# A change to a kernel

A Trainium2 kernel in raw Bass. Each change is traced through the code before it is run; then its result is given, and at the end why.

## The kernel

This version passes the check below. Parts that the changes do not touch are left out, as marked.

~~~python
import concourse.bass as bass
from concourse import mybir
from contextlib import ExitStack
class Chain:
    def __init__(self, engine, sem, base=0):
        self.engine, self.sem, self.base, self.n = engine, sem, base, 0
    def link(self, instruction):
        self.n += 1
        instruction.then_inc(self.sem, 1)
        self.engine.wait_ge(self.sem, self.base + self.n)
def reuse(engine, sem, n):
    if not (isinstance(n, int) and n == 0):
        engine.wait_ge(sem, n)
def loop_halves(engine, first, end, turn):
    rounds = (end - first) // 2
    with engine.Fori(0, rounds) as k:
        for u in (0, 1):
            turn(k * 2 + (first + u), (first + u) % 2, k + (first + u) // 2)
    for i in range(first + 2 * rounds, end):
        turn(i, i % 2, i // 2)
def gnn_kernel(nc, x, src, dst, edge, W1, b1, g1, be1, W2, b2, g2, be2, W3, b3, eps1, out):
# ... lines 22 to 26 left out
    AX = mybir.AxisListType.X
    ds = bass.ds
    P = 128
    NODES, D = x.shape
    EDGES = edge.shape[0]
    EPS = 1e-5
    TG = 5
    EG = TG * P
    S = 5
    G = EDGES // EG
    SB = G // S
    WIN = 48
    NW = -(-NODES // WIN)
    HC = TG * D
    NP = 125
# ... lines 42 to 44 left out
    PT = S * CT
    PIECES = NT // PT
    CHUNKS = NT // CT
    TABLE_POOL = 3 * NODES // 4
    assert EDGES == G * EG and G == SB * S and SB <= P and NODES == NP * NT and NT == PIECES * PT
    edge_v = edge.rearrange("(g p j) c -> g p j c", p=P, j=TG)
    src_v = src.rearrange("(sb n) -> sb n", sb=SB)
    dst_v = dst.rearrange("(sb n) -> sb n", sb=SB)
    first_v = dst.rearrange("(o g n) -> o g n", o=1, n=EG)[:, :, 0]
    x_v = x.rearrange("(p t) c -> p t c", p=NP)
    out_v = out.rearrange("(p t) c -> p (t c)", p=NP)
    h_dram = nc.dram_tensor("h_scratch", (G, P, HC), fp32, kind="Internal").ap()
    x1_dram = nc.dram_tensor("x1_scratch", (NODES, D), fp32, kind="Internal").ap()
    counts_dram = nc.dram_tensor("counts_scratch", (NODES,), fp32, kind="Internal").ap()
    shares_dram = nc.dram_tensor("shares_scratch", (NODES,), fp32, kind="Internal").ap()
    x1_v = x1_dram.rearrange("(p t) c -> p (t c)", p=NP)
    def col(v):
        return v.rearrange("(a b) -> a b", b=1)
    ctx = ExitStack()
    with ctx:
        def sb(where, name, shape, dt=fp32):
            return where.enter_context(nc.sbuf_tensor(name, shape, dt))
        in_use = []
        def sem(name):
            in_use.append(nc.alloc_semaphore(name))
            return in_use[-1]
        def sems(name):
            return [sem(f"{name}{s}") for s in range(S)]
        def clear_semaphores():
            nc.clear_and_free_semaphores(list(in_use))
            nc.all_engine_barrier()
            in_use.clear()
        steps = ctx.enter_context(nc.semaphore("steps"))
# ... lines 78 to 84 stand in the diff
        src_idx = sb(ctx, "src_idx", [P, (SB + 1) * S * TG], int32)
        rel5 = sb(ctx, "rel5", [P, G, TG])
        base_all = sb(ctx, "base_all", [P, G])
        base_row = sb(ctx, "base_row", [1, SB, 8], int32)
        idx_ring = sb(ctx, "idx_ring", [P, S, TG], int32)
        ident = sb(ctx, "ident", [P, P])
        halves = sb(ctx, "halves", [P, P])
        window = sb(ctx, "window", [P, WIN])
        flag = sb(ctx, "flag", [1, 1], int32)
        W1_sb = sb(ctx, "W1_sb", [2 * D, D])
        W2_sb = sb(ctx, "W2_sb", [2 * D, D])
        W3T = sb(ctx, "W3T", [2 * D, D])
        b1c = sb(ctx, "b1c", [P, 1])
        g1c = sb(ctx, "g1c", [P, 1])
        be1c = sb(ctx, "be1c", [P, 1])
        b2c = sb(ctx, "b2c", [D, 1])
        g2c = sb(ctx, "g2c", [D, 1])
        be2c = sb(ctx, "be2c", [D, 1])
        b3c = sb(ctx, "b3c", [D, 1])
        eps_c = sb(ctx, "eps_c", [P, 1])
        scale1 = sb(ctx, "scale1", [P, D])
        shift1 = sb(ctx, "shift1", [P, D])
        b1_row = sb(ctx, "b1_row", [P, D])
        scale2 = sb(ctx, "scale2", [D, 1])
        shift2 = sb(ctx, "shift2", [D, 1])
        epsP = sb(ctx, "epsP", [P, 1])
        PS = ctx.enter_context(nc.psum_tensor("PS", [P, 8, 512], fp32))
        def banks(first, n, parts, cols):
            return PS[0:parts, first:first + n, :].rearrange("p b c -> p (b c)")[:, 0:cols]
        x3 = x_nodes[:, :].rearrange("p (t c) -> p t c", c=D)
        table_t = table[:, 0:NODES].rearrange("f (p t) -> f t p", t=NT)
        idx_flat = idx_ring[:, :, :].rearrange("p s j -> p (s j)")
        window_regs = [nc.vector.alloc_register(f"window_reg{s}") for s in range(S)]
        def load_windows(dve, i):
            dve.load(window_regs, base_row[0:1, ds(i, 1), 0:S].rearrange("o a q -> o (a q)"))
        def windows_of_turn(dve):
            return [dve.snap(reg, min_val=0, max_val=NODES - 1) for reg in window_regs]
        def index_tiles(rows):
            return rows[:, :].bitcast(fp32).rearrange("sb (q p j) -> sb q j p", q=S, j=TG)
        def turn_indices(pe, n, q, tiles, put):
            for j in range(TG):
                to = banks(2 * (n % 2), 2, P, TG * P)[:, j * P:j * P + SB]
                last = nc.tensor.transpose(to, tiles[:, q, j, :], ident[0:SB, 0:SB])
            last.then_inc(put, 1)
        def take_indices(n, q, to):
            put = banks(2 * (n % 2), 2, P, TG * P).rearrange("p (j c) -> p j c", j=TG)
            return nc.vector.tensor_copy(to.rearrange("p (sb q j) -> p q j sb", q=S, j=TG)[:, q, :, :],
                                         put[:, :, 0:SB])
# ... lines 133 to 137 left out
        with ExitStack() as here:
            dst_rows = sb(here, "dst_rows", [SB, S * EG], int32)
            base_in = sb(here, "base_in", [1, G], int32)
            base_f = sb(here, "base_f", [1, G])
# ... lines 142 to 144 left out
            with ExitStack() as prep:
                src_rows = sb(prep, "src_rows", [SB, S * EG], int32)
                iota_i = sb(prep, "iota_i", [P, WIN], int32)
# ... lines 148 to 155 left out
                with nc.Block() as block:
# ... lines 157 to 173 left out
                    def _(pool):
# ... lines 175 to 186 left out
                        nc.gpsimd.tensor_copy(window[:, :], iota_i[:, :]).then_inc(s_const, 1)
# ... lines 188 to 197 left out
                    def _(dve):
# ... lines 199 to 204 left out
                        for q in range(S):
                            dve.wait_ge(pieces_put, q + 1)
                            take_indices(q, q, src_idx[:, 0:G * TG]).then_inc(pieces_taken, 1)
# ... lines 208 to 226 left out
            hot = sb(here, "hot_a", [P, S, TG, WIN], bf16)
# ... lines 228 to 237 left out
            hot_ready = sems("a_hot_ready")
            count_added = sem("count_added")
            e_loaded = sems("e_loaded")
            gathered = gathered_x
            rows_done = sems("rows_done")
# ... lines 243 to 245 left out
            h_ready = sems("h_ready")
            h_stored = sems("h_stored")
# ... lines 248 to 250 left out
            idx_ready = sems("idx_ready")
# ... lines 252 to 258 left out
            with nc.Block() as block:
                @block.sync
                def _(sp):
                    def turn(i):
                        for s in range(S):
                            reuse(sp, rows_done[s], i)
                            sp.dma_start(Z[:, s, :, D:2 * D], edge_v[i * S + s]).then_inc(e_loaded[s], 16)
# ... lines 266 to 270 left out
                def _(pool):
                    def turn(i):
                        for s in range(S):
                            reuse(pool, idx_ready[s], i)
                            reuse(pool, rows_done[s], i)
                            carry_wait(pool)
                            for j in range(TG):
                                nc.gpsimd.indirect_dma_start(
                                    out=Z[:, s, j, 0:D], out_offset=None, in_=x,
                                    in_offset=bass.IndirectOffsetOnAxis(ap=idx_ring[:, s, j:j + 1], axis=0)
                                ).then_inc(gathered[s], 16)
# ... lines 282 to 285 left out
                def _(pe):
# ... lines 287 to 292 left out
                    for c in range(0, G, 512):
                        n = min(512, G - c)
                        last = nc.tensor.matmul(PS[:, 4 + c // 512, 0:n], ones_row[:, :],
                                                base_f[0:1, c:c + n], start=True, stop=True)
                    last.then_inc(base_put, 1)
# ... lines 298 to 304 left out
                    def turn(i):
                        for s in range(S):
# ... lines 307 to 309 left out
                            pe.wait_ge(e_loaded[s], i * 16 + 16)
                            pe.wait_ge(gathered[s], i * (16 * TG) + 16 * TG)
                            for j in range(TG):
                                last = nc.tensor.transpose(banks(rows_at, 2, P, EG)[:, j * P:(j + 1) * P],
                                                           Z[:, s, j, :], ident[:, :])
                            last.then_inc(rows_done[s], 1)
# ... lines 316 to 318 left out
                            for half in (0, 1):
# ... lines 320 to 322 left out
                                last = nc.tensor.matmul(h[lo:lo + D, 2 * P:HC], W1_sb[:, :],
                                                        ZT[:, 4 * P + lo:4 * P + lo + D], start=True, stop=True)
                            pe.wait_ge(hot_ready[s], i + 1)
                            for j in range(TG):
                                last = nc.tensor.matmul(PS[0:D, 4 + s % 2, HC:HC + WIN], ones_bf[:, :], hot[:, s, j, :],
                                                        start=(j == 0), stop=(j == TG - 1))
                            last.then_inc(ht_put, 1)
# ... lines 330 to 335 left out
                            for j in range(TG):
                                for lo in (0, D):
                                    last = nc.tensor.matmul(PS[lo:lo + D, 6 + s % 2, j * D:(j + 1) * D],
                                                            ZT[:, j * P + lo:j * P + lo + D], W1_sb[:, :],
                                                            start=True, stop=True)
                            last.then_inc(h_put, 1)
# ... lines 342 to 344 left out
                    pe.wait_ge(count_added, G)
# ... lines 346 to 355 left out
                def _(act):
# ... lines 357 to 360 left out
                    def turn(i):
                        for s in range(S):
                            act.wait_ge(rows_done[s], i + 1)
                            reuse(act, h_put, i * S + s)
                            act.activation(ZT[:, :], banks(2 * (s % 2), 2, P, EG), ACT.Copy).then_inc(zt_taken, 1)
                            if s > 0:
                                store(i, s - 1)
                            elif not isinstance(i, int):
                                store(i - 1, S - 1)
# ... lines 370 to 375 left out
                    for s in range(S):
                        act.wait_ge(h_stored[s], 16 * SB)
                @block.vector
                def _(dve):
# ... lines 380 to 387 left out
                    for q in range(S):
                        dve.wait_ge(dst_put, q + 1)
                        take_indices(q, q, rel5[:, :, :].rearrange("p g j -> p (g j)")).then_inc(dst_taken, 1)
# ... lines 391 to 401 left out
                    nc.vector.tensor_tensor(bad[:, :], most[:, :], least[:, :], ALU.add).then_inc(bad_ready, 1)
                    for c in (0, D):
                        last = nc.vector.tensor_tensor(halves[:, c:c + D], ident[:, 0:D], ident[:, D:P], ALU.add)
# ... lines 405 to 412 left out
                    def turn(i):
                        load_windows(dve, i)
                        firsts = windows_of_turn(dve)
                        for s in range(S):
                            g = i * S + s
                            nc.vector.tensor_tensor(
                                hot[:, s, :, :], window[:, :].unsqueeze(1).to_broadcast([P, TG, WIN]),
                                rel5[:, ds(g, 1), :].rearrange("p a t -> p (a t)").unsqueeze(2)
                                .to_broadcast([P, TG, WIN]), ALU.is_equal).then_inc(hot_ready[s], 1)
                            dve.wait_ge(ht_put, g + 1)
                            nc.vector.bn_stats(stats[:, ds(i * (6 * S) + 6 * s, 6)],
                                               PS[:, 4 + s % 2, 0:HC]).then_inc(stats_done, 1)
# ... lines 425 to 454 left out
                    for n, one in enumerate((scale_col, shift_col)):
                        last = nc.vector.tensor_scalar(spread[:, n, :], ident[0:D, 0:D], one[0:D, :], None, ALU.mult)
# ... lines 457 to 461 left out
        def pass_b(here):
            h_turns = sb(here, "h_turns", [P, 2, S, HC])
            normed = sb(here, "normed", [P, 2, S * TG, D])
            hot = sb(here, "hot", [P, 2, S * TG, WIN])
            msg = sb(here, "msg", [P, S, TG, D])
# ... lines 467 to 470 left out
            hot_ready = sem("hot_ready")
            shifted = sem("shifted")
            msg_ready = sem("msg_ready")
            summed = sem("summed")
            added = sem("added")
# ... lines 476 to 479 left out
            with nc.Block() as block:
                @block.sync
                def _(sp):
                    def turn(i, half, n):
                        if not isinstance(i, int) or i >= 2:
                            sp.wait_ge(scaled, (i - 1) * len(SCALE_STEPS))
                        sp.dma_start(h_turns[:, half, :, :], h_dram[ds(i * S, S)].rearrange("g p c -> p g c")
                                     ).then_inc(h_loaded[half], 16)
# ... lines 488 to 492 left out
                    def turn(i, half, n):
                        for s in range(S):
                            pool.wait_ge(scaled, count_of(i, s, SCALE_STEPS))
                            rows = normed[:, half, tiles_of(s), :]
                            nc.gpsimd.tensor_tensor(rows, rows, shift1[:, :].unsqueeze(1).to_broadcast([P, TG, D]),
                                                    ALU.add).then_inc(shifted, 1)
# ... lines 499 to 502 left out
                    def turn(i, half, n):
                        for s in range(S):
                            act.wait_ge(shifted, i * S + s + 1)
                            if not isinstance(i, int) or i >= 1:
                                act.wait_ge(summed, i * S + (s + 1 - S))
                            act.activation(msg[:, s, :, :], normed[:, half, tiles_of(s), :], ACT.Silu
                                           ).then_inc(msg_ready, 1)
# ... lines 510 to 512 left out
                def _(pe):
                    def turn(i, half, n):
                        for s in range(S):
                            pe.wait_ge(hot_ready, count_of(i, s, HOT_STEPS))
                            pe.wait_ge(msg_ready, i * S + s + 1)
                            if not isinstance(i, int) or i >= 1:
                                pe.wait_ge(added, i * S + (s + 2 - S))
                            for j in range(TG):
                                last = nc.tensor.matmul(PS[D:P, s, 0:WIN], msg[:, s, j, :], hot[:, half, s * TG + j, :],
                                                        start=(j == 0), stop=(j == TG - 1))
                            last.then_inc(summed, 1)
# ... lines 524 to 526 left out
                def _(dve):
                    def one_hot(i, half, a, b):
                        nc.vector.tensor_tensor(
                            hot[:, half, a * TG:b * TG, :],
                            window[:, :].unsqueeze(1).to_broadcast([P, (b - a) * TG, WIN]),
                            rel5[:, ds(i * S + a, b - a), :].rearrange("p g t -> p (g t)").unsqueeze(2)
                            .to_broadcast([P, (b - a) * TG, WIN]), ALU.is_equal).then_inc(hot_ready, 1)
# ... lines 534 to 538 left out
                    def add(i, s, first):
                        dve.wait_ge(summed, i * S + s + 1)
                        dve.wait_ge(added, i * S + s + 1)
                        nc.vector.tensor_tensor(table[D:P, ds(first, WIN)], table[D:P, ds(first, WIN)],
                                                PS[D:P, s, 0:WIN], ALU.add).then_inc(added, 1)
                    def turn(i, half, n):
                        firsts = windows_of_turn(dve)
                        dve.wait_ge(h_loaded[half], n * 16 + 16)
                        for s, (a, b) in enumerate(SCALE_STEPS):
                            add(i - 1, s, firsts[s])
                            scale(half, a, b)
                        for s, (a, b) in enumerate(HOT_STEPS, len(SCALE_STEPS)):
                            if s == S - 1:
                                load_windows(dve, i)
                            add(i - 1, s, firsts[s])
                            one_hot(i, half, a, b)
# ... lines 555 to 574 left out
        with ExitStack() as here:
            h_slot = sb(here, "h_slot", [P, TG, D])
            msg = sb(here, "msg_g", [P, TG, 2 * D])
            hot = sb(here, "hot_g", [P, TG, WIN])
# ... lines 579 to 581 left out
            msg_ready = sem("gb_msg_ready")
            hot_ready = sem("gb_hot_ready")
            summed = sem("gb_summed")
            added = sem("gb_added")
# ... lines 586 to 588 left out
            with nc.Block() as block:
                @block.sync
                def _(sp):
                    with sp.If(sp.value_load(flag[0:1, 0:1], min_val=0, max_val=1) > 0):
                        with sp.Fori(0, G) as g:
                            sp.wait_ge(msg_ready, g + 1)
                            sp.dma_start(h_slot[:, :, :].rearrange("p t c -> p (t c)"), h_dram[g]).then_inc(h_in, 16)
                @block.scalar
                def _(act):
                    with act.If(act.value_load(flag[0:1, 0:1], min_val=0, max_val=1) > 0):
                        act.sem_inc(msg_ready, 1)
                        with act.Fori(0, G) as g:
                            act.wait_ge(normed, g + 1)
                            act.wait_ge(added, g * NW + 1)
                            act.activation(msg[:, :, D:2 * D], h_slot[:, :, :], ACT.Silu).then_inc(msg_ready, 1)
                @block.tensor
                def _(pe):
                    with pe.If(pe.value_load(flag[0:1, 0:1], min_val=0, max_val=1) > 0):
                        pe.wait_ge(ones_set, 1)
                        pe.sem_inc(summed, 1)
                        with pe.Fori(0, G) as g:
                            pe.wait_ge(msg_ready, g + 2)
                            carry_wait(pe)
                            with pe.Fori(0, NW) as w:
                                pe.wait_ge(hot_ready, g * NW + w + 1)
                                pe.wait_ge(added, g * NW + w + 1)
                                for j in range(TG):
                                    last = nc.tensor.matmul(PS[:, 1, 0:WIN], msg[:, j, :], hot[:, j, :],
                                                            start=(j == 0), stop=(j == TG - 1))
                                last.then_inc(summed, 1)
                @block.vector
                def _(dve):
                    with dve.If(dve.value_load(flag[0:1, 0:1], min_val=0, max_val=1) > 0):
                        nc.vector.memset(msg[:, :, 0:D], 1.0).then_inc(ones_set, 1)
                        dve.sem_inc(added, 1)
                        dve.sem_inc(moved_on, 1)
                        with dve.Fori(0, G) as g:
# ... lines 626 to 630 left out
                            nc.vector.tensor_tensor(
                                h_slot[:, :, :], h_slot[:, :, :],
                                shift1[:, :].unsqueeze(1).to_broadcast([P, TG, D]), ALU.add).then_inc(normed, 1)
# ... lines 634 to 637 left out
                            with dve.Fori(0, NW) as w:
                                dve.wait_ge(summed, g * NW + w + 1)
                                dve.wait_ge(moved_on, g * NW + w + 1)
                                nc.vector.tensor_tensor(
                                    hot[:, :, :], window[:, :].unsqueeze(1).to_broadcast([P, TG, WIN]),
                                    cur[:, 0, :].unsqueeze(2).to_broadcast([P, TG, WIN]),
                                    ALU.is_equal).then_inc(hot_ready, 1)
                                dve.wait_ge(hot_ready, g * NW + w + 1)
                                nc.vector.tensor_scalar(cur[:, 0, :], cur[:, 0, :], -float(WIN), None,
                                                        ALU.add).then_inc(moved_on, 1)
                                dve.wait_ge(summed, g * NW + w + 2)
                                dve.wait_ge(added, g * NW + w + 1)
                                nc.vector.tensor_tensor(table[:, ds(w * WIN, WIN)], table[:, ds(w * WIN, WIN)],
                                                        PS[:, 1, 0:WIN], ALU.add).then_inc(added, 1)
# ... lines 652 to 655 left out
        def norm_vector(dve, turned, sm, square, mean, var):
            def moment(i):
                dve.wait_ge(sm["squared"], i + 1)
                carry_wait(dve)
                nc.vector.reduce_sum(var[:, ds(i * PT, PT)], square[:, :, :], AX).then_inc(sm["var_ready"], 1)
            def turn(i):
# ... lines 662 to 664 left out
                nc.vector.tensor_tensor(z, z, banks(0, 3, NP, PT * D).rearrange("p (t c) -> p t c", c=D),
                                        ALU.add).then_inc(sm["z_ready"], 1)
# ... lines 667 to 681 left out
        def norm_act(act, sm, square, var, activations):
            def squares(i):
# ... lines 684 to 686 left out
                act.activation(square[:, :, :], x3[:, ds(i * PT, PT), :], ACT.Square).then_inc(sm["squared"], 1)
# ... lines 688 to 697 left out
        def norm_turn_back(pe, i, s, sm, act_ring, act_ready, act_turned):
# ... lines 699 to 702 left out
            for t in range(CT):
                n = s * CT + t
                last = nc.tensor.transpose(banks(0, 3, NP, PT * D)[:, n * D:(n + 1) * D],
                                           act_ring[:, s, t * NP:(t + 1) * NP], ident[0:D, 0:D])
            last.then_inc(act_turned[s], 1)
        clear_semaphores()
        with ExitStack() as here:
# ... lines 710 to 722 left out
            x_loaded = sems("x_loaded")
            x_turned = sems("x_turned")
# ... lines 725 to 732 left out
            xT_ready = sems("xT_ready")
# ... lines 734 to 740 left out
            act_ready = sems("act_ready")
            act_turned = sems("act_turned")
            norm_n = norm_sems("norm_n")
            x1_ready = sems("x1_ready")
            x1_stored = [sems("x1_stored_a"), sems("x1_stored_b")]
            x1_turned = sems("x1_turned")
            x1T_ready = sems("x1T_ready")
# ... lines 748 to 754 left out
            with nc.Block() as block:
                @block.sync
                def _(sp):
                    def turn(i):
                        for s in range(S):
                            reuse(sp, x_turned[s], i)
                            sp.dma_start(x_ring[:, s, :, :], x_v[:, ds((i * S + s) * CT, CT), :]
                                         ).then_inc(x_loaded[s], 16)
# ... lines 763 to 765 left out
                    def turn(i, half, n):
                        for s in range(S):
                            sp.wait_ge(x1_ready[s], i + 1)
                            sp.dma_start(x1_v[:, ds((i * S + s) * (CT * D), CT * D)],
                                         x1_tiles(half, s, 0, CT).rearrange("p t c -> p (t c)")
                                         ).then_inc(x1_stored[half][s], 16)
# ... lines 772 to 777 left out
                def _(pool):
                    pool.dma_start(counts_dram.rearrange("(o n) -> o n", o=1), table[0:1, 0:NODES]).then_inc(counts_out, 16)
# ... lines 780 to 794 left out
                def _(pe):
                    def turn(i):
                        for s in range(S):
                            pe.wait_ge(x_loaded[s], i * 16 + 16)
                            reuse(pe, xT_ready[s], i * 2)
                            carry_wait(pe)
                            for u in range(2):
                                last = nc.tensor.transpose(PS[:, s, u * NP:(u + 1) * NP],
                                                           x_ring[:, s, 2 * u:2 * u + 2, :].rearrange("p t c -> p (t c)"),
                                                           ident[0:NP, 0:NP])
                            last.then_inc(x_turned[s], 1)
# ... lines 806 to 812 left out
                    def turn(i):
                        for s in range(S):
                            if not isinstance(i, int):
                                pe.wait_ge(h2_ready, (i - 1) * S + s + 1)
                            nc.tensor.matmul(PS[0:D, s, 0:CN].rearrange("f (t p) -> f t p", t=CT),
                                             W2_sb[:, :], table_t[:, ds((i * S + s) * CT, CT), :],
                                             start=True, stop=True).then_inc(h2_put, 1)
# ... lines 820 to 823 left out
                    def turn(i):
                        for s in range(S):
                            norm_turn_back(pe, i, s, norm_n, act_ring, act_ready, act_turned)
# ... lines 827 to 830 left out
                    def turn(i, half, n):
                        for s in range(S):
                            pe.wait_ge(x1_ready[s], i + 1)
                            reuse(pe, x1T_ready[s], i * 2)
                            carry_wait(pe)
                            for u in range(2):
                                last = nc.tensor.transpose(PS[:, s, u * NP:(u + 1) * NP],
                                                           x1_tiles(half, s, 2 * u, 2 * u + 2)
                                                           .rearrange("p t c -> p (t c)"), ident[0:NP, 0:NP])
                            last.then_inc(x1_turned[s], 1)
# ... lines 841 to 843 left out
                def _(act):
                    act.wait_ge(counts_out, 16)
                    def turn(i):
                        for s in range(S):
                            act.wait_ge(x_turned[s], i + 1)
                            carry_wait(act)
                            for odd in range(2):
                                act.activation(x_rows(i, s, odd), x_put(s, odd), ACT.Copy).then_inc(xT_ready[s], 1)
# ... lines 852 to 854 left out
                    def turn(i):
                        for s in range(S):
                            act.wait_ge(h2_put, i * S + s + 1)
                            carry_wait(act)
                            act.activation(table_t[0:D, ds((i * S + s) * CT, CT), :],
                                           PS[0:D, s, 0:CN].rearrange("f (t p) -> f t p", t=CT),
                                           ACT.Identity, bias=b2c[:, :]).then_inc(h2_ready, 1)
                    turn(0)
                    with act.Fori(1, PIECES) as i:
# ... lines 864 to 867 left out
                    def silu(i):
                        for s in range(S):
                            reuse(act, act_turned[s], i)
                            carry_wait(act)
                            act.activation(act_ring[:, s, :].rearrange("f (t p) -> f t p", t=CT),
                                           table_t[0:D, ds((i * S + s) * CT, CT), :], ACT.Silu,
                                           bias=shift2[:, :], scale=scale2[:, :]).then_inc(act_ready[s], 1)
                    norm_act(act, norm_n, square, var_z, silu)
                    def turn(i):
                        for s in range(S):
                            act.wait_ge(x1_turned[s], i + 1)
                            carry_wait(act)
                            for odd in range(1 if s in ODD_BY_DVE else 2):
                                act.activation(x_rows(i, s, odd), x_put(s, odd), ACT.Identity,
                                               scale=eps1c[odd * D:(odd + 1) * D, :]).then_inc(x1T_ready[s], 1)
                    turn(0)
                    with act.Fori(1, PIECES) as i:
                        turn(i)
                @block.vector
                def _(dve):
                    chain = Chain(dve, count_chain)
                    nc.vector.tensor_scalar(eps1c[:, :], eps_c[:, :], 1.0, None, ALU.add)
# ... lines 890 to 892 left out
                    for n in range(3):
                        sums = table[D:P, n * QUARTER:(n + 1) * QUARTER]
                        dve.wait_ge(shares_in[n], 16)
                        nc.vector.tensor_tensor(sums, sums, shares[D:P, n, :], ALU.mult).then_inc(means_done, 1)
                    def turn(i):
                        for s in range(S):
                            k = i * S + s
                            dve.wait_ge(h2_ready, k + 1)
                            nc.vector.bn_stats(stats[:, ds(k * 6, 6)], table_t[0:D, ds(k * CT, CT), :]
                                               ).then_inc(h2_stats, 1)
                    turn(0)
                    with dve.Fori(1, PIECES) as i:
                        turn(i)
                    dve.wait_ge(h2_stats, CHUNKS)
                    nc.vector.bn_aggr(moments[:, :], stats[:, :]).then_inc(var2_in, 1)
                    dve.wait_ge(root2, 1)
                    chain = Chain(dve, n_chain)
                    chain.link(nc.vector.reciprocal(root[:, :], root[:, :]))
                    chain.link(nc.vector.tensor_tensor(scale2[:, :], root[:, :], g2c[:, :], ALU.mult))
                    chain.link(nc.vector.tensor_tensor(root[:, :], moments[:, 0:1], scale2[:, :], ALU.mult))
                    nc.vector.tensor_tensor(shift2[:, :], be2c[:, :], root[:, :], ALU.subtract).then_inc(bn2_ready, 1)
                    norm_vector(dve, act_turned, norm_n, square, mean_z, var_z)
                    def turn(i, half, n):
                        for s in range(S):
                            tiles = ds((i * S + s) * CT, CT)
                            if not isinstance(i, int) or i >= 2:
                                dve.wait_ge(x1_turned[s], i - 1)
                                dve.wait_ge(x1_stored[half][s], n * 16)
                            nc.vector.tensor_tensor(x1_tiles(half, s, 0, CT), x3[:, tiles, :],
                                                    var_z[:, tiles].unsqueeze(2).to_broadcast([NP, CT, D]),
                                                    ALU.mult).then_inc(x1_ready[s], 1)
                            if s - 2 in ODD_BY_DVE:
                                dve.wait_ge(x1_turned[s - 2], i + 1)
                                nc.vector.tensor_scalar(x_rows(i, s - 2, 1), x_put(s - 2, 1), eps1c[D:P, :], None,
                                                        ALU.mult).then_inc(x1T_ready[s - 2], 1)
                    turn(0, 0, 0)
                    turn(1, 1, 0)
# ... lines 930 to 1028 stand in the diff
            msg = sb(here, "msg_h", [P, TG, D])
            hot = sb(here, "hot_h", [P, TG, WIN])
            cur = sb(here, "cur_h", [P, 2, TG])
            e_in = sem("gc_e_in")
            idx_in = sem("gc_idx_in")
            rows_in = gathered_general
            sum_in = sem("gc_sum_in")
            msg_ready = sem("gc_msg_ready")
            hot_ready = sem("gc_hot_ready")
            summed = sem("gc_summed")
            added = sem("gc_added")
            moved_on = sem("gc_moved_on")
            gc_chain = sem("gc_chain")
            with nc.Block() as block:
                @block.sync
                def _(sp):
                    with sp.If(sp.value_load(flag[0:1, 0:1], min_val=0, max_val=1) > 0):
                        with sp.Fori(0, G) as g:
                            sp.wait_ge(msg_ready, g + 1)
                            sp.dma_start(E[:, :, :], edge_v[g]).then_inc(e_in, 16)
                @block.gpsimd
                def _(pool):
                    with pool.If(pool.value_load(flag[0:1, 0:1], min_val=0, max_val=1) > 0):
                        with pool.Fori(0, G) as g:
                            pool.wait_ge(idx_in, g + 1)
                            carry_wait(pool)
                            for j in range(TG):
                                nc.gpsimd.indirect_dma_start(
                                    out=X[:, j, :], out_offset=None, in_=x1_dram,
                                    in_offset=bass.IndirectOffsetOnAxis(ap=idx_ring[:, 0, j:j + 1], axis=0)
                                ).then_inc(rows_in, 16)
                @block.scalar
                def _(act):
                    with act.If(act.value_load(flag[0:1, 0:1], min_val=0, max_val=1) > 0):
                        act.sem_inc(msg_ready, 1)
                        with act.Fori(0, G) as g:
                            act.wait_ge(sum_in, g + 1)
                            act.wait_ge(added, g * NW + 1)
                            act.activation(msg[:, :, :], E[:, :, :], ACT.Relu).then_inc(msg_ready, 1)
                @block.tensor
                def _(pe):
                    with pe.If(pe.value_load(flag[0:1, 0:1], min_val=0, max_val=1) > 0):
                        pe.sem_inc(summed, 1)
                        with pe.Fori(0, G) as g:
                            pe.wait_ge(msg_ready, g + 2)
                            carry_wait(pe)
                            with pe.Fori(0, NW) as w:
                                pe.wait_ge(hot_ready, g * NW + w + 1)
                                pe.wait_ge(added, g * NW + w + 1)
                                for j in range(TG):
                                    last = nc.tensor.matmul(PS[D:P, 1, 0:WIN], msg[:, j, :], hot[:, j, :],
                                                            start=(j == 0), stop=(j == TG - 1))
                                last.then_inc(summed, 1)
                @block.vector
                def _(dve):
                    with dve.If(dve.value_load(flag[0:1, 0:1], min_val=0, max_val=1) > 0):
                        dve.sem_inc(added, 1)
                        dve.sem_inc(moved_on, 1)
                        with dve.Fori(0, G) as g:
                            nc.vector.tensor_copy(idx_ring[:, 0, :], src_idx[:, ds(g * TG, TG)]).then_inc(idx_in, 1)
                            dve.wait_ge(e_in, g * 16 + 16)
                            dve.wait_ge(rows_in, g * (16 * TG) + 16 * TG)
                            nc.vector.tensor_tensor(E[:, :, :], X[:, :, :], E[:, :, :], ALU.add).then_inc(sum_in, 1)
                            chain = Chain(dve, gc_chain, g * 6)
                            dve.wait_ge(moved_on, g * NW + 1)
                            outside(dve, chain, cur, rel5[:, ds(g, 1), :].rearrange("p a t -> p (a t)"),
                                    base_all[:, ds(g, 1)], P)
                            carry_wait(dve)
                            with dve.Fori(0, NW) as w:
                                dve.wait_ge(summed, g * NW + w + 1)
                                dve.wait_ge(moved_on, g * NW + w + 1)
                                nc.vector.tensor_tensor(
                                    hot[:, :, :], window[:, :].unsqueeze(1).to_broadcast([P, TG, WIN]),
                                    cur[:, 0, :].unsqueeze(2).to_broadcast([P, TG, WIN]),
                                    ALU.is_equal).then_inc(hot_ready, 1)
                                dve.wait_ge(hot_ready, g * NW + w + 1)
                                nc.vector.tensor_scalar(cur[:, 0, :], cur[:, 0, :], -float(WIN), None,
                                                        ALU.add).then_inc(moved_on, 1)
                                dve.wait_ge(summed, g * NW + w + 2)
                                dve.wait_ge(added, g * NW + w + 1)
                                nc.vector.tensor_tensor(table[D:P, ds(w * WIN, WIN)], table[D:P, ds(w * WIN, WIN)],
                                                        PS[D:P, 1, 0:WIN], ALU.add).then_inc(added, 1)
        clear_semaphores()
        with ExitStack() as here:
# ... lines 1113 to 1116 left out
            lin_put = sems("lin_put")
            act_ready = sems("o_act_ready")
            act_turned = sems("o_act_turned")
# ... lines 1120 to 1122 left out
            with nc.Block() as block:
                @block.sync
                def _(sp):
                    def turn(i):
                        sp.wait_ge(y_ready, i + 1)
                        sp.dma_start(out_v[:, ds(i * (PT * D), PT * D)],
                                     x_nodes[:, ds(i * (PT * D), PT * D)]).then_inc(y_stored, 16)
# ... lines 1130 to 1165 left out
                    def turn(i):
                        y = x3[:, ds(i * PT, PT), :]
                        nc.vector.tensor_tensor(y, y, var_z[:, ds(i * PT, PT)].unsqueeze(2).to_broadcast(wide_z),
                                                ALU.mult).then_inc(y_ready, 1)
# ... lines 1170 to 1191 left out
~~~

## The check

Each version is built for the chip and then run in the instruction-level simulator with its race detector on. The run must end, and the outputs must be finite and agree with the reference within bounds. A version can fail by a data race, a semaphore race, a deadlock, NaN or inf, wrong values, a read of memory that it has not written, or a refusal by the build. The simulator fills memory that was never written with NaN and refuses most reads of bytes that still belong to an earlier tile.

## Change 1, to the kernel above

~~~diff
--- before.py
+++ after.py
@@ -78,7 +78,7 @@
         def carry_wait(engine):
             engine.sem_inc(steps, 1)
         gathered_x = [ctx.enter_context(nc.semaphore(f"gathered_x{s}")) for s in range(S)]
-        gathered_x1 = [ctx.enter_context(nc.semaphore(f"gathered_x1{s}")) for s in range(S)]
+        gathered_x1 = [ctx.enter_context(nc.semaphore(f"gathered_x1{s}")) for s in range(2 * S)]
         gathered_general = ctx.enter_context(nc.semaphore("gathered_general"))
         table = sb(ctx, "table", [P, NODES + WIN])
         x_nodes = sb(ctx, "x_nodes", [NP, NT * D])
@@ -930,99 +930,115 @@
                     loop_halves(dve, 2, PIECES, turn)
         clear_semaphores()
         with ExitStack() as here:
-            E = sb(here, "E", [P, S, TG, D])
-            X = sb(here, "X", [P, S, TG, D])
-            msg = sb(here, "msg_c", [P, S, TG, D])
-            hot = sb(here, "hot_c", [P, S, TG, WIN])
-            e_loaded = sems("c_e_loaded")
+            RING = 2 * S
+            E = sb(here, "E", [P, RING, TG, D])
+            X = sb(here, "X", [P, RING, TG, D])
+            msg = sb(here, "msg_c", [P, RING, TG, D])
+            hot = sb(here, "hot_c", [P, RING, TG, WIN])
+            e_loaded = [sem(f"c_e_loaded{r}") for r in range(RING)]
             gathered = gathered_x1
-            sum_ready = sems("sum_ready")
-            idx_ready = sems("c_idx_ready")
-            hot_ready = sems("c_hot_ready")
-            msg_ready = sems("c_msg_ready")
-            summed = sems("c_summed")
+            sum_ready = sem("sum_ready")
+            hot_ready = sem("c_hot_ready")
+            msg_ready = sem("c_msg_ready")
+            summed = sem("c_summed")
             added = sem("c_added")
-            idx_first = sem("idx_first")
             x1_kept = sem("x1_kept")
+            def later(i):
+                return not isinstance(i, int) or i >= 2
             with nc.Block() as block:
                 @block.sync
                 def _(sp):
-                    def turn(i):
-                        for s in range(S):
-                            reuse(sp, msg_ready[s], i)
-                            sp.dma_start(E[:, s, :, :], edge_v[i * S + s]).then_inc(e_loaded[s], 16)
-                    turn(0)
+                    def turn(i, half, n):
+                        for s in range(S):
+                            r = half * S + s
+                            if later(i):
+                                sp.wait_ge(msg_ready, i * S + (s + 1 - RING))
+                            sp.dma_start(E[:, r, :, :], edge_v[i * S + s]).then_inc(e_loaded[r], 16)
+                    turn(0, 0, 0)
+                    turn(1, 1, 0)
                     sp.dma_start(x_nodes[:, :], x1_v).then_inc(x1_kept, 16)
-                    with sp.Fori(1, SB) as i:
-                        turn(i)
+                    loop_halves(sp, 2, SB, turn)
                     sp.wait_ge(x1_kept, 16)
                 @block.gpsimd
                 def _(pool):
-                    pool.wait_ge(idx_first, 1)
-                    def turn(i):
-                        for s in range(S):
-                            reuse(pool, idx_ready[s], i)
-                            reuse(pool, sum_ready[s], i)
+                    for g in range(G):
+                        r = g % RING
+                        if g >= RING:
+                            pool.wait_ge(sum_ready, g + 1 - RING)
                             carry_wait(pool)
-                            for j in range(TG):
-                                nc.gpsimd.indirect_dma_start(
-                                    out=X[:, s, j, :], out_offset=None, in_=x1_dram,
-                                    in_offset=bass.IndirectOffsetOnAxis(ap=idx_ring[:, s, j:j + 1], axis=0)
-                                ).then_inc(gathered[s], 16)
-                    turn(0)
-                    with pool.Fori(1, SB) as i:
-                        turn(i)
+                        for j in range(TG):
+                            n = g * TG + j
+                            nc.gpsimd.indirect_dma_start(
+                                out=X[:, r, j, :], out_offset=None, in_=x1_dram,
+                                in_offset=bass.IndirectOffsetOnAxis(ap=src_idx[:, n:n + 1], axis=0)
+                            ).then_inc(gathered[r], 16)
                 @block.scalar
                 def _(act):
-                    def turn(i):
-                        for s in range(S):
-                            act.wait_ge(sum_ready[s], i + 1)
-                            reuse(act, summed[s], i)
-                            act.activation(msg[:, s, :, :], E[:, s, :, :], ACT.Relu).then_inc(msg_ready[s], 1)
-                    turn(0)
-                    with act.Fori(1, SB) as i:
-                        turn(i)
+                    def turn(i, half, n):
+                        for s in range(S):
+                            r = half * S + s
+                            act.wait_ge(sum_ready, i * S + s + 1)
+                            if later(i):
+                                act.wait_ge(summed, i * S + (s + 1 - RING))
+                            act.activation(msg[:, r, :, :], E[:, r, :, :], ACT.Relu).then_inc(msg_ready, 1)
+                    turn(0, 0, 0)
+                    turn(1, 1, 0)
+                    loop_halves(act, 2, SB, turn)
                 @block.tensor
                 def _(pe):
-                    def turn(i):
-                        for s in range(S):
-                            pe.wait_ge(msg_ready[s], i + 1)
-                            pe.wait_ge(hot_ready[s], i + 1)
-                            reuse(pe, added, i * S + max(s - 1, 0))
+                    def turn(i, half, n):
+                        for s in range(S):
+                            r = half * S + s
+                            pe.wait_ge(hot_ready, i * S + s + 1)
+                            pe.wait_ge(msg_ready, i * S + s + 1)
+                            if later(i):
+                                pe.wait_ge(added, i * S + (s + 1 - RING))
+                            at = half * WIN
                             for j in range(TG):
-                                last = nc.tensor.matmul(PS[D:P, s % 2, 0:WIN], msg[:, s, j, :], hot[:, s, j, :],
+                                last = nc.tensor.matmul(PS[D:P, s, at:at + WIN], msg[:, r, j, :], hot[:, r, j, :],
                                                         start=(j == 0), stop=(j == TG - 1))
-                            last.then_inc(summed[s], 1)
-                    turn(0)
-                    with pe.Fori(1, SB) as i:
-                        turn(i)
+                            last.then_inc(summed, 1)
+                    turn(0, 0, 0)
+                    turn(1, 1, 0)
+                    loop_halves(pe, 2, SB, turn)
                 @block.vector
                 def _(dve):
-                    nc.vector.tensor_copy(idx_flat, src_idx[:, 0:S * TG]).then_inc(idx_first, 1)
-                    def turn(i):
-                        load_windows(dve, i)
+                    def one_hot(i, half, s):
+                        if later(i):
+                            dve.wait_ge(summed, i * S + (s + 1 - RING))
+                        nc.vector.tensor_tensor(
+                            hot[:, half * S + s, :, :], window[:, :].unsqueeze(1).to_broadcast([P, TG, WIN]),
+                            rel5[:, ds(i * S + s, 1), :].rearrange("p a t -> p (a t)").unsqueeze(2)
+                            .to_broadcast([P, TG, WIN]), ALU.is_equal).then_inc(hot_ready, 1)
+                    def edge_sum(half, s, n):
+                        r = half * S + s
+                        dve.wait_ge(e_loaded[r], n * 16 + 16)
+                        dve.wait_ge(gathered[r], n * (16 * TG) + 16 * TG)
+                        nc.vector.tensor_tensor(E[:, r, :, :], X[:, r, :, :], E[:, r, :, :],
+                                                ALU.add).then_inc(sum_ready, 1)
+                    def add(i, half, s, first):
+                        at = half * WIN
+                        dve.wait_ge(summed, i * S + s + 1)
+                        if not isinstance(i, int) or i * S + s > 0:
+                            dve.wait_ge(added, i * S + s)
+                        nc.vector.tensor_tensor(table[D:P, ds(first, WIN)], table[D:P, ds(first, WIN)],
+                                                PS[D:P, s, at:at + WIN], ALU.add).then_inc(added, 1)
+                    def turn(i, half, n):
                         firsts = windows_of_turn(dve)
                         for s in range(S):
-                            g = i * S + s
-                            reuse(dve, summed[s], i)
-                            nc.vector.tensor_tensor(
-                                hot[:, s, :, :], window[:, :].unsqueeze(1).to_broadcast([P, TG, WIN]),
-                                rel5[:, ds(g, 1), :].rearrange("p a t -> p (a t)").unsqueeze(2)
-                                .to_broadcast([P, TG, WIN]), ALU.is_equal).then_inc(hot_ready[s], 1)
-                            dve.wait_ge(e_loaded[s], i * 16 + 16)
-                            dve.wait_ge(gathered[s], i * (16 * TG) + 16 * TG)
-                            nc.vector.tensor_tensor(E[:, s, :, :], X[:, s, :, :], E[:, s, :, :],
-                                                    ALU.add).then_inc(sum_ready[s], 1)
-                            nc.vector.tensor_copy(idx_ring[:, s, :],
-                                                  src_idx[:, ds(i * (S * TG) + (S + s) * TG, TG)]
-                                                  ).then_inc(idx_ready[s], 1)
-                            dve.wait_ge(summed[s], i + 1)
-                            reuse(dve, added, g)
-                            nc.vector.tensor_tensor(table[D:P, ds(firsts[s], WIN)], table[D:P, ds(firsts[s], WIN)],
-                                                    PS[D:P, s % 2, 0:WIN], ALU.add).then_inc(added, 1)
-                    turn(0)
-                    with dve.Fori(1, SB) as i:
-                        turn(i)
+                            if s == S - 1:
+                                load_windows(dve, i)
+                            one_hot(i, half, s)
+                            edge_sum(half, s, n)
+                            add(i - 1, 1 - half, s, firsts[s])
+                    load_windows(dve, 0)
+                    for s in range(S):
+                        one_hot(0, 0, s)
+                        edge_sum(0, s, 0)
+                    turn(1, 1, 0)
+                    loop_halves(dve, 2, SB, turn)
+                    for s, first in enumerate(windows_of_turn(dve)):
+                        add(SB - 1, (SB - 1) % 2, s, first)
         with ExitStack() as here:
             E = sb(here, "E_g", [P, TG, D])
             X = sb(here, "X_g", [P, TG, D])
~~~

### Trace

1. The diff, hunk by hunk.
- Hunk 1: `gathered_x1` grows from 5 to 10 semaphores.
- Hunk 2, buffers: `E`, `X`, `msg`, `hot` go from 5 to `RING` = 10 slots. `e_loaded` has 10 semaphores; `sum_ready`, `hot_ready`, `msg_ready`, `summed` become single counters; `idx_ready` and `idx_first` go.
- Sync: loads into `E[:, r]`, r = half*5 + s, with turns 0 and 1 peeled.
- Pool: a Python loop over G; offsets read straight from `src_idx[:, n:n + 1]`.
- Act: Relu into `msg[:, r]`.
- PE: output moves from bank `s % 2` to `PS[D:P, s, at:at + WIN]`, `at = half * WIN`.
- DVE: `add` is delayed by one turn; `load_windows` moves to s = 4; the `idx_ring` copies go.

2. Slots and `loop_halves`. With first = 2, `turn(k*2+2+u, u, k+1)` gives i = 2, 3 the halves 0, 1 and n = 1. Group g = 5i + s uses r = (i % 2)*5 + s = g % 10, which equals Pool's `r = g % RING`. The DMA waits `n * 16 + 16` and `n * 80 + 80` are 16/80 for turns 0 and 1, 32/160 for turns 2 and 3. Each slot owns its semaphore, and a slot is refilled only after a wait that follows the earlier DVE wait. The counts agree.

3. Reuse of `E`, `X`, `msg`, `hot`.
- `E[r]` is last read by the Relu of group g−10; `sp.wait_ge(msg_ready, g + 1 - 10)` is its completion count: g = 10 waits for 1.
- `X[r]` is read by `edge_sum` of g−10; `pool.wait_ge(sum_ready, g + 1 - RING)` covers it.
- `msg[r]` and `hot[r]` are read by the matmuls of g−10; Act and `one_hot` both wait `summed >= g - 9`.
Each counter has one producing engine, so a value names one instruction.

4. The removed index ring. Pool now reads `src_idx`, written by `take_indices(q, q, src_idx[:, 0:G * TG])` in an earlier block, with `clear_semaphores()` barriers between. The largest n is G*TG − 1, inside the written range. The old copy put `src_idx[:, (5i' + s)*TG + j]` into the ring, the same column as `g * TG + j`. `idx_first` and `idx_ready` guarded only `idx_ring`, which this block no longer touches. The general pass writes `idx_ring[:, 0, :]` itself before `idx_in`.

5. Window registers. `load_windows(dve, 0)` precedes turn 1, whose `firsts` serve `add(0, …)`. Turn i loads row i at s = 4, for turn i+1 or the tail `add(SB - 1, …)`. Does `firsts[4]` survive the reload just before `add(i - 1, 1 - half, 4, firsts[4])`? It came from `dve.snap` at the top of the turn, which turns the register into a value before the reload. Whether that value is a copy is the builder's matter and no verdict is rested on it.

6. Can the waits form a cycle? DVE turn 1, s = 0: `one_hot(1,1,0)`, `edge_sum`, then `add(0,0,0)` waits `summed >= 1`, which needs `hot_ready >= 1` and `msg_ready >= 1`, both given in the prologue. PE group 10 waits `added >= 1`, given in DVE turn 1. `one_hot` for g = 10 waits `summed >= 1`. Every wait points backwards. The table chain `dve.wait_ge(added, i * S + s)` orders consecutive read-modify-writes, and group 0 skips it.

7. PSUM banks: which groups share one? Groups g and g+5 both sit in bank s, partitions 64 to 127, at columns 0:48 and 48:96. Bank 0 by hand:
- group 0 writes columns 0:48, no wait on `added`;
- group 5 writes columns 48:96, `later(1)` is false, no wait on `added`;
- group 10 writes columns 0:48 after `added >= 1`.
The old code had `reuse(pe, added, i * S + max(s - 1, 0))`, so bank `s % 2` was free of the reader of group g−2 before the write. The new wait `added >= g - 9` covers only the reader of group g−10, the same columns. The reader of group g−5, in the other columns of the same bank, needs `added >= g - 4`.

8. Is PE's write of group 5 ordered against the DVE read of group 0? DVE turn 1, s = 0 issues:
- `one_hot(1,1,0)`: `hot_ready` → 6;
- `edge_sum(1,0,0)`: `sum_ready` → 6;
- `add(0,0,0)`: waits `summed >= 1`, reads `PS[D:P, 0, 0:48]`.
Act waits `sum_ready >= 6` and gives `msg_ready` = 6. PE waits `hot_ready >= 6` and `msg_ready >= 6`, then writes `PS[D:P, 0, 48:96]`. Both waits come from DVE instructions issued before `add(0,0,0)`, so PE learns nothing of that add. In the other direction the add waits only for `summed >= 1`, not 6. The two accesses are unordered. The Trainium skill, "PSUM — Partial Sum Buffer", states that a TensorE write and a VectorE read on one bank and quadrant collide even at disjoint columns, and that guarding must go by bank, not address. Both accesses span quadrants 2 and 3 of bank 0. This is a bank conflict.

9. Middle and last turns. Turn 2, s = 0: `edge_sum` gives `sum_ready` = 11, then `add(1,1,0)` reads bank 0 columns 48:96 after `summed >= 6`. PE group 10 writes bank 0 columns 0:48 after `msg_ready >= 11` and `added >= 1`; the add in question raises `added` to 6. Unordered again. In turn SB−1 the same pair recurs for each s. The tail adds wait for their own group's `summed`, and no later matmul of this pass writes those banks.

10. The written-bits. `start=(j == 0)` for group 5 clears the bits of the whole bank 0 on those quadrants. The same PSUM page says only bits are cleared and the data stay readable, and group 0's accumulation has ended, since matmuls complete in program order. The sums at 0:48 are therefore not spoiled by the clear itself.

11. Space and legality. With D = 64 (2*D = 128 partitions of `W1_sb`), a slot of `E`, `X` or `msg` is 1280 bytes and of `hot` 960, so 4800 bytes a slot and 24,000 more per partition. NODES and G are not printed, so the total cannot be formed. The offset AP is a static int32 SBUF column, as before. Pool's unrolled loop has no gate but `sum_ready`, allowing 50 gathers in flight; on a limit for that count the Trainium skill does not say.

12. Weighing. The slot counts, index columns and wait graph close. The fault of step 8 is structural: no semaphore orders the matmuls of group g+5 against the add of group g in the same bank and quadrants, on any schedule, first at groups 5 and 0 in bank 0. A refusal for space is possible but not shown by the printed lines. The forecast is a data race, reported as a PSUM bank conflict in this pass.

Verdict before the run: it fails with a data race (chance of passing: 17 in 100).

### Result

The version failed with a data race.

~~~text
PsumBankConflict: PSUM bank conflict (core 0): PE WRITE(PS) and the earlier DVE READ(PS) both use PSUM bank 0, partitions 64-95, and nothing orders them: the earlier instruction is DVE instruction #4540 and engine PE is only synchronized with DVE instructions through #4539.
Prior Instruction I-14525 : DVE TensorTensor out=[dt.float32@table_set:R[DVE_tmp_14530][[12548, 64], [1, 48]]] in=[dt.float32@table_set:R[DVE_tmp_14530][[12548, 64], [1, 48]], dt.float32@PS_set+262144:[[4096, 64], [1, 48]]] op=AluOpType.add  update:S[c_added]++1
Current Instruction I-14277 :  PE Matmult wait:S[c_msg_ready]>=6 out=[dt.float32@PS_set+262192:[[4096, 64], [1, 48]]] in=[dt.float32@hot_c_set+1200:[[2400, 128], [1, 48]], dt.float32@msg_c_set+1600:[[3200, 128], [1, 64]]] start_tensor_calc=True stop_tensor_calc=False tile_size=(128, 64) tile_position=(0, 64) 
~~~

## Trying a fix

Step 8 found this. The PE matmul at PS +262192 (column 48 of bank 0, slot 5 in `hot` and `msg`) is group 5, gated by `c_msg_ready` >= 6. DVE instruction #4540 is group 0's add, while PE is synchronized only through #4539. PE needs `added >= g - 4`.

~~~diff
--- before.py
+++ after.py
@@ -992,6 +992,6 @@
                             pe.wait_ge(hot_ready, i * S + s + 1)
                             pe.wait_ge(msg_ready, i * S + s + 1)
-                            if later(i):
-                                pe.wait_ge(added, i * S + (s + 1 - RING))
+                            if not isinstance(i, int) or i >= 1:
+                                pe.wait_ge(added, i * S + (s + 1 - S))
                             at = half * WIN
                             for j in range(TG):
~~~

Group g now waits for the add of group g-5, the last reader of its bank, from turn 1 on; this also covers g-10. DVE issues `one_hot` and `edge_sum` of g before that add, and the add needs only `summed >= g - 4`, so no cycle arises. The ten slots and the delayed add stay, and no space is added. The main remaining risk is a later fault hidden by the first, such as in the window registers or tail adds, whose pattern matches `pass_b`. Chance of passing: 88 in 100.

The patched version passed the check.

The conflict is gone and the run found no second fault; the patched version was not run on a chip. The patch cures the fault. PE's group g now waits for the add of group g-5. Before the patch it was already held behind the add of group g-6, because DVE issues `edge_sum` of g after that add. The bank has no outstanding reader when PE writes it, so the two column halves are no longer needed. "the add needs only `summed >= g - 4`" is false: it also waits for `added >= g - 5`. That the tail adds match `pass_b` was guessed from left-out lines.

## Why change 1 failed

The deciding rule is in the Trainium skill, "PSUM — Partial Sum Buffer": a TensorE write and a VectorE read on one bank and quadrant collide even at disjoint columns, so the wait has to go by bank and quadrant, not by column. The earlier kernel was protected by `reuse(pe, added, i * S + max(s - 1, 0))`. On a chip an overlap raises `PSUM_COLLISION` and the read can return wrong sums.

The trace in hindsight. The forecast was right. Steps 7 and 8 decided it. Step 6 holds: the waits form no cycle, and the stronger wait added none. Step 7 names group g−2 as the old bank's earlier reader, which fits only s ≥ 2; for s = 0 it was group g−1 and for s = 1 group g−3, and the old wait covered both. Step 4 rested on the printed `clear_semaphores()` barriers and holds; step 5 left the builder's `snap` open, and step 11 lacked unprinted sizes. The build accepted space and operands. The patched version leaves the window reload and Pool's unrolled gathers as they were, which clears both in the simulator only. Step 9's later conflicts were not reached in the failing run; the patched wait closes them.

To carry over. When a change double-buffers a matmul output by column offset inside one PSUM bank, check that PE's write is ordered after the last reader of that bank and quadrant, not merely of those columns, including the peeled turns where the wait is skipped.
